# A change to a kernel

A Trainium2 kernel in Tile for eight cores. Each change is traced through the code before it is run; then its result is given, and at the end why.

## The inputs

From the reference program:

~~~python
kernel_name = 'mk_adaln_d1_jaxref_r8_4765b1'
~~~

The reference program's inputs, by name, type and shape, before any split over the cores:

~~~text
L0_attn_hidden_states: bfloat16 [8, 256, 256]
L0_attn_Wq: bfloat16 [256, 32, 64]
L0_attn_bq: bfloat16 [32, 64]
L0_attn_Wk: bfloat16 [256, 8, 64]
L0_attn_bk: bfloat16 [8, 64]
L0_attn_Wv: bfloat16 [256, 8, 64]
L0_attn_bv: bfloat16 [8, 64]
L0_attn_Wo: bfloat16 [32, 64, 256]
L0_attn_bo: bfloat16 [256]
L0_attn_sinks: bfloat16 [32]
L0_ffn_gate_w: bfloat16 [256, 64]
L0_ffn_bias: bfloat16 [64]
L0_ffn_w_gate: bfloat16 [64, 256, 96]
L0_ffn_w_up: bfloat16 [64, 256, 96]
L0_ffn_w_down: bfloat16 [64, 96, 256]
L0_ffn_ws_gate: bfloat16 [256, 96]
L0_ffn_ws_up: bfloat16 [256, 96]
L0_ffn_ws_down: bfloat16 [96, 256]
L0_c: bfloat16 [8, 256]
L0_wmod: bfloat16 [256, 1536]
~~~

## The kernel

This version passes the check below.

~~~python
import numpy as np
import ml_dtypes
from concourse import mybir
import concourse.bass as bass
A = mybir.AluOpType
F = mybir.ActivationFunctionType
X = mybir.AxisListType
bf = mybir.dt.bfloat16
f32 = mybir.dt.float32
f32r = mybir.dt.float32r
f16 = mybir.dt.float16
ALL = ("core_a", "core_b", "hbm")
G8 = [list(range(8))]
def input_shard_spec():
    return {
        "L0_attn_hidden_states": (ALL, None, None),
        "L0_c": (ALL, None),
        "L0_ffn_w_gate": (ALL, None, None),
        "L0_ffn_w_up": (ALL, None, None),
        "L0_ffn_w_down": (ALL, None, None),
    }
def _consts():
    half = 32
    inv = (1.0 / np.float32(150000.0) ** (np.arange(half, dtype=np.float32) * np.float32(2.0) / np.float32(64))).astype(np.float32)
    t = np.arange(256, dtype=np.float32)
    fr = (t[:, None] * inv[None, :]).astype(np.float32)
    cos = np.tile(np.cos(fr).T.astype(np.float32), (4, 1))
    sin = np.tile(np.sin(fr).T.astype(np.float32), (4, 1))
    rope = np.concatenate([cos, sin], 1).astype(np.float32)
    idf = np.eye(128, dtype=np.float32)
    tri = (np.arange(128)[:, None] < np.arange(128)[None, :]).astype(np.float32)
    iota = np.repeat(np.arange(48, dtype=np.float32), 8)[None, :].repeat(128, 0)
    cb = np.concatenate([tri, np.ones((128, 128), np.float32), idf, iota], 1).astype(ml_dtypes.bfloat16)
    slot = np.arange(384)
    rep = np.zeros((4, 32, 2, 3, 128), np.float32)
    for r in range(2):
        for t in range(3):
            rep[:, 8 * r + slot[128 * t:128 * t + 128] // 48, r, t, np.arange(128)] = 1
    rep = rep.reshape(128, -1).astype(ml_dtypes.bfloat16)
    srow = (slot % 48).reshape(3, 128).T.astype(np.float32)
    m = np.zeros((8, 8), np.float32)
    for r in range(8):
        m[r, :r] = 1.0 / 128
    msk = np.tile(m.reshape(1, 64), (128, 1))
    cf = np.concatenate([idf, srow, -srow, msk], 1).astype(np.float32)
    return rope, cb, rep, cf
def kernel(tc, ins, outs):
    nc = tc.nc
    out = outs[0]
    ins = {k: v[tuple(slice(None) for _ in v.shape)] for k, v in ins.items()}
    rope_n, cb_n, rep_n, cf_n = _consts()
    rope_d = nc.inline_tensor(rope_n, name="c_rope")
    cb_d = nc.inline_tensor(cb_n, name="c_bf")
    rep_d = nc.inline_tensor(rep_n, name="c_rep")
    cf_d = nc.inline_tensor(cf_n, name="c_f")
    V, S, P, T = nc.vector, nc.scalar, nc.gpsimd, nc.tensor
    with tc.sbuf_pool(name="w", bufs=1) as wp, tc.sbuf_pool(name="act", bufs=1) as ap:
        def load(name, shape, src, dt=bf, eng=None):
            t = wp.tile(shape, dt, name=name)
            (eng or nc.sync).dma_start(out=t[:], in_=src)
            return t
        wmod = ins["L0_wmod"].rearrange("(k p) n -> p k n", p=128)
        cT = load("cT", [128, 2], ins["L0_c"][0].rearrange("(k p) -> p k", p=128), eng=nc.scalar)
        xs = load("xs", [128, 2, 256], ins["L0_attn_hidden_states"][0].rearrange("(t p) m -> p t m", p=128))
        brow = wp.tile([1, 3584], bf, name="brow")
        bqv = ins["L0_attn_bq"].rearrange("(b j t) d -> b t j d", b=2, j=4)
        wm = wp.tile([128, 2, 1536], bf, name="wm")
        nc.sync.dma_start(out=wm[:, :, 0:512], in_=wmod[:, :, 0:512])
        cf = load("cf", [128, 198], cf_d[:, :], f32)
        for b in range(2):
            nc.gpsimd.dma_start(out=brow[:, 1024 * b:1024 * b + 1024].rearrange("o (t j d) -> o t j d", t=4, j=4), in_=bqv[b].unsqueeze(0))
        nc.gpsimd.dma_start(out=brow[:, 2048:2560], in_=ins["L0_attn_bk"].rearrange("h d -> (h d)").unsqueeze(0))
        wk = load("wk", [128, 2, 512], ins["L0_attn_Wk"].rearrange("(k p) h d -> p k (h d)", p=128))
        rope = load("rope", [128, 2, 256], rope_d[:, :].rearrange("p (a t) -> p a t", a=2), f32)
        wq = wp.tile([128, 2, 2, 4, 256], bf, name="wq")
        wqs = ins["L0_attn_Wq"].rearrange("(k p) (b j t) d -> p k b t j d", p=128, b=2, j=4)
        def loadq(b, t):
            for k in range(2):
                nc.sync.dma_start(out=wq[:, k, b, t].rearrange("p (j d) -> p j d", j=4), in_=wqs[:, k, b, t])
        loadq(0, 0)
        wv = load("wv", [128, 2, 512], ins["L0_attn_Wv"].rearrange("(k p) h d -> p k (h d)", p=128))
        nc.sync.dma_start(out=brow[:, 2560:3072], in_=ins["L0_attn_bv"].rearrange("h d -> (h d)").unsqueeze(0))
        loadq(0, 1)
        sink = load("sink", [128, 32], ins["L0_attn_sinks"].unsqueeze(0).to_broadcast([128, 32]))
        loadq(0, 2)
        for i in range(2):
            nc.sync.dma_start(out=brow[:, 3072 + 256 * i:3328 + 256 * i], in_=ins["L0_attn_bo"].unsqueeze(0))
        loadq(0, 3)
        for t in range(4):
            loadq(1, t)
        wo = load("wo", [128, 16, 256], ins["L0_attn_Wo"].rearrange("(c a) d m -> (a d) c m", a=2))
        nc.sync.dma_start(out=wm[:, :, 512:1536], in_=wmod[:, :, 512:1536])
        cb = load("cb", [128, 768], cb_d[:, :])
        gw = load("gw", [128, 2, 64], ins["L0_ffn_gate_w"].rearrange("(k p) e -> p k e", p=128))
        ebias = load("ebias", [128, 64], ins["L0_ffn_bias"].unsqueeze(0).to_broadcast([128, 64]))
        wsg = load("wsg", [128, 2, 96], ins["L0_ffn_ws_gate"].rearrange("(k p) f -> p k f", p=128))
        wsu = load("wsu", [128, 2, 96], ins["L0_ffn_ws_up"].rearrange("(k p) f -> p k f", p=128))
        wsd = load("wsd", [96, 256], ins["L0_ffn_ws_down"][:, :])
        rep = load("rep", [128, 6, 128], rep_d[:, :].rearrange("e (k r) -> e k r", k=6))
        weg = load("weg", [128, 8, 2, 96], ins["L0_ffn_w_gate"].rearrange("e (k p) f -> p e k f", p=128))
        weu = load("weu", [128, 8, 2, 96], ins["L0_ffn_w_up"].rearrange("e (k p) f -> p e k f", p=128))
        wed = load("wed", [96, 8, 256], ins["L0_ffn_w_down"].rearrange("e f m -> f e m"))
        idf = cf[:, 0:128]
        srow = cf[:, 128:131]
        nsrow = cf[:, 131:134]
        tri = cb[:, 0:128]
        ones_b = cb[:, 128:256]
        idb = cb[:, 256:384]
        iota48 = cb[:, 384:768].rearrange("p (s e) -> p s e", e=8)
        h2all = ap.tile([128, 8, 512], bf, name="h2all")
        posall = ap.tile([128, 8, 24], bf, name="posall")
        totall = ap.tile([128, 8, 64], bf, name="totall")
        yall = [ap.tile([128, 8, 256], bf, name="yall%d" % i) for i in range(3)]
        outall = [ap.tile([128, 8, 256], bf, name="outall%d" % i) for i in range(2)]
        pid = nc.gpsimd.partition_id()
        with tc.collective(
            replica_groups=G8,
            shared_outs=[h2all[:], posall[:], totall[:]] + [y[:] for y in yall] + [o[:] for o in outall],
            sems=7,
        ) as cc:
            with tc.psum_pool(name="psA", bufs=1) as ps, tc.sbuf_pool(name="actA", bufs=1) as apa:
                attn_and_x1(nc, tc, ap, apa, ps, ins, dict(
                    cT=cT, xs=xs, cf=cf, wm=wm, brow=brow, wk=wk, rope=rope, wq=wq, wv=wv, sink=sink, wo=wo, idf=idf,
                    idb=idb, ones_b=ones_b, pid=pid, gw=gw, ebias=ebias), out_d := {})
            with tc.psum_pool(name="psB", bufs=1) as ps, tc.sbuf_pool(name="actB", bufs=1, reuse_waits="tile") as apb:
                moe(nc, tc, apb, ps, cc, out, dict(
                    out_d, idf=idf, idb=idb, tri=tri, cb=cb, ones_b=ones_b, iota48=iota48, srow=srow, nsrow=nsrow, xs=xs,
                    wsg=wsg, wsu=wsu, wsd=wsd, rep=rep, weg=weg, weu=weu, wed=wed, h2all=h2all,
                    posall=posall, totall=totall, yall=yall, outall=outall))
def attn_and_x1(nc, tc, gp, ap, ps, ins, c, res):
    order = {mybir.EngineType.PE, mybir.EngineType.Activation, mybir.EngineType.DVE, mybir.EngineType.Pool}
    with tc.manual_schedule(engines=order):
        part2 = _attn(nc, tc, gp, ap, ps, ins, c, res)
    safe_attention(nc, tc, ap, ps, c, res["fb"], res)
    with tc.manual_schedule(engines=order):
        part2()
def safe_attention(nc, tc, ap, ps, c, a, res):
    V, S, P, T = nc.vector, nc.scalar, nc.gpsimd, nc.tensor
    idh, o, vaug, one1, brow, oT = a["idh"], a["o"], a["vaug"], a["one1"], a["brow"], a["oT"]
    nbad = nc.values_load(a["bad"][0:1, 0:1], min_val=0, max_val=8192)
    with tc.If(nbad != 0):
        msk = ap.tile([128, 2, 256], f32, name="fb_msk")
        P.memset(msk[:], 0.0)
        P.affine_select(msk[:, 0], msk[:, 0], pattern=[[-1, 256]], compare_op=A.is_ge, fill=-1e30, base=128, channel_multiplier=1)
        P.affine_select(msk[:, 1], msk[:, 1], pattern=[[1, 256]], compare_op=A.is_ge, fill=-1e30, base=0, channel_multiplier=-1)
        sinkf = ap.tile([128, 32], f32, name="fb_sink")
        V.tensor_copy(sinkf[:], c["sink"][:])
        with tc.For_i(0, 2) as b:
            with tc.For_i(0, 4) as t:
                bs, ts_ = bass.ds(b, 1), bass.ds(t, 1)
                st = {}
                for nm, idx in (("qrh", bass.ds(b * 4 + t, 1)), ("qrl", bass.ds(b * 4 + t, 1)), ("krh", bs), ("krl", bs)):
                    st[nm] = ap.tile([128, 2, 256], f16, tag="fb_" + nm, bufs=1, name="fb_" + nm)
                    V.tensor_copy(st[nm][:].rearrange("p w k -> p (w k)"), a[nm][:, idx].rearrange("p a w k -> p (a w k)"))
                for j in range(4):
                    r = slice(32 * j, 32 * j + 32)
                    sq = ps.tile([128, 2, 256], f32, tag="pj", bufs=2, name="fb_s")
                    for qt in range(2):
                        n = 0
                        for qx, kx in ((st["qrh"], st["krh"]), (st["qrl"], st["krh"]), (st["qrh"], st["krl"])):
                            for w in range(2):
                                T.matmul(sq[:, qt], qx[r, w, qt * 128:qt * 128 + 128], kx[r, w, :], start=n == 0, stop=n == 5)
                                n += 1
                    sm = ap.tile([128, 2, 256], f32, tag="fb_sm", bufs=1, name="fb_sm")
                    V.scalar_tensor_tensor(sm[:], sq[:], 0.125, msk[:], A.mult, A.add)
                    sk = ap.tile([128, 1], f32, tag="fb_sk", bufs=1, name="fb_sk")
                    V.tensor_copy(sk[:], sinkf[:, bass.ds(b * 16 + t + 4 * j, 1)])
                    mx = ap.tile([128, 2], f32, tag="fb_mx", bufs=1, name="fb_mx")
                    V.tensor_reduce(mx[:], sm[:], X.X, A.max)
                    V.tensor_scalar(mx[:], mx[:], sk[:], -1.0, A.max, A.mult)
                    den = ap.tile([128, 2], f32, tag="fb_den", bufs=1, name="fb_den")
                    se = ap.tile([128, 2], f32, tag="fb_se", bufs=1, name="fb_se")
                    for qt in range(2):
                        S.activation(sm[:, qt], sm[:, qt], F.Exp, bias=mx[:, qt:qt + 1])
                        S.activation(se[:, qt:qt + 1], sk[:], F.Exp, bias=mx[:, qt:qt + 1])
                    V.tensor_reduce(den[:], sm[:], X.X, A.add)
                    V.tensor_tensor(den[:], den[:], se[:], A.add)
                    V.reciprocal(den[:], den[:])
                    pn = ap.tile([128, 2, 256], f16, tag="fb_p", bufs=1, name="fb_p")
                    V.tensor_tensor(pn[:], sm[:], den[:].unsqueeze(2).to_broadcast([128, 2, 256]), A.mult)
                    pt = ps.tile([128, 2, 2, 128], f16, tag="av", bufs=1, name="fb_pt")
                    for kt in range(2):
                        for qt in range(2):
                            T.transpose(pt[:, kt, qt], pn[:, qt, kt * 128:kt * 128 + 128], idh[:])
                    pT = ap.tile([128, 2, 2, 128], f16, tag="fb_pT", bufs=1, name="fb_pT")
                    S.activation(pT[:], pt[:], F.Copy)
                    av = ps.tile([128, 2, 64], f32, tag="pj", bufs=2, name="fb_av")
                    for qt in range(2):
                        for kt in range(2):
                            T.matmul(av[:, qt], pT[:, kt, qt], vaug[:, kt, bass.ds(b * 4 + j, 1), 0:64].rearrange("p a b -> p (a b)"), start=kt == 0, stop=kt == 1)
                    V.tensor_copy(o[:, :, bs, j, ts_, :].rearrange("p a b c d -> p a (b c d)"), av[:])
        T.matmul(a["acc"][:], one1[:, 0:128], brow[:, 3072:3584], start=True, stop=False, skip_group_check=True)
        with tc.For_i(0, 2) as b:
            for t in (0, 2):
                po = ps.tile([128, 4, 2, 128], f16, tag="pj", bufs=2, name="fb_po")
                for j in range(4):
                    for qt in range(2):
                        T.transpose(po[:, j, qt], o[:, qt, bass.ds(b, 1), j, t:t + 2, :].rearrange("p c a d -> p (c a d)"), idh[:])
                for j in range(4):
                    S.activation(oT[:, bass.ds(b * 8 + 2 * j + t // 2, 1), :].rearrange("p a k -> p (a k)"), po[:, j].rearrange("p q k -> p (q k)"), F.Copy)
                for j in range(4):
                    ch = bass.ds(b * 8 + 2 * j + t // 2, 1)
                    for qt in range(2):
                        T.matmul(a["acc"][:, qt * 256:(qt + 1) * 256], oT[:, ch, qt * 128:(qt + 1) * 128].rearrange("p a k -> p (a k)"),
                                 c["wo"][:, ch].rearrange("p a k -> p (a k)"), start=False, stop=False, skip_group_check=True)
def _attn(nc, tc, gp, ap, ps, ins, c, res):
    V, S, P, T = nc.vector, nc.scalar, nc.gpsimd, nc.tensor
    idf = c["idf"]
    def pj(name, shape=(128, 512), dt=f32):
        return ps.tile(list(shape), dt, tag="pj", bufs=2, name=name)
    mhalf = gp.tile([128, 2], f32, name="mhalf")
    mrow = gp.tile([128, 8], f32, name="mrow")
    mmat = gp.tile([128, 8, 128], bf, name="mmat")
    hidz = gp.tile([96, 10, 128], bf, name="hidz")
    off = gp.tile([128, 8, 8], f32, name="off")
    onec = gp.tile([128, 1], f32, name="onec")
    gwf = gp.tile([128, 2, 64], f32, name="gwf")
    ebias2 = gp.tile([128, 64], f32, name="ebias2")
    modc2 = gp.tile([128, 4], f32, name="modc2")
    P.memset(mhalf[:], -0.5)
    one1 = ap.tile([1, 256], bf, name="one1")
    V.memset(one1[:], 1.0)
    wrm = ap.tile([128, 512], bf, name="wrm")
    V.memset(wrm[:], 0.0)
    wrs = ap.tile([128, 1], f32, name="wrs")
    V.memset(wrs[:], 0.0)
    S.activation(wrs[:], wrs[:], F.Exp)
    pw0 = ps.tile([128, 512], f32, tag="av", bufs=1, name="pw0")
    def warm(k, n=512):
        for _ in range(k):
            T.matmul(pw0[:, 0:n], wrm[:, 0:128], wrm[:, 0:n], start=True, stop=True)
    warm(8)
    vaug = ap.tile([128, 2, 8, 66], f16, name="vaug")
    P.memset(vaug[:, :, :, 64:66], 1.0)
    xs = c["xs"]
    st = ap.tile([128, 2, 6], f32, name="st")
    mv = ap.tile([128, 2, 2], f32, name="mv")
    ve = ap.tile([128, 2], f32, name="ve")
    rs = ap.tile([128, 2], f32, name="rs")
    xn = ap.tile([128, 2, 256], f32, name="xn")
    th = ap.tile([128, 2], f32, name="th")
    S.activation(th[:], c["cT"][:], F.Tanh, scale=0.5)
    sil = ap.tile([128, 2], f32, name="sil")
    silh = ap.tile([128, 2, 2], f16, name="silh")
    V.bn_stats(st[:, 0], xs[:, 0])
    V.scalar_tensor_tensor(sil[:], th[:], 1.0, c["cT"][:], A.add, A.mult)
    V.tensor_scalar(silh[:, :, 0], sil[:], 0.5, None, A.mult)
    V.scalar_tensor_tensor(silh[:, :, 1], sil[:], 0.5, silh[:, :, 0], A.mult, A.subtract)
    V.bn_stats(st[:, 1], xs[:, 1])
    for t in range(2):
        V.bn_aggr(mv[:, t], st[:, t])
    V.tensor_scalar(ve[:], mv[:, :, 1], 1e-5, None, A.add)
    P.tensor_tensor(rs[:], ve[:], mhalf[:], A.pow)
    pm = pj("pm")
    for i in range(4):
        n = 0
        for k in range(2):
            for hl in range(2):
                T.matmul(pm[:, i:i + 1], c["wm"][:, k, i * 128:(i + 1) * 128], silh[:, k, hl:hl + 1], start=n == 0, stop=n == 3)
                n += 1
    modc = ap.tile([128, 4], f32, name="modc")
    V.tensor_copy(modc[:, 0:2], pm[:, 0:2])
    V.tensor_scalar(modc[:, 2:4], pm[:, 2:4], 1.0, None, A.add)
    brow = c["brow"]
    pb = ps.tile([128, 512], f32, tag="acc", bufs=1, name="pb")
    for i in range(20):
        b, r = (i // 8, i % 8) if i < 16 else ((i - 16) // 2, (i - 16) % 2)
        base = (b * 1024 + (r // 2) * 256 + r % 2) if i < 16 else (2048 + 256 * b + r)
        T.matmul(pb[:, i:1 + i], brow[:, base:base + 256 - r % 2:2], one1[:, 0:1], start=True, stop=True)
    warm(1)
    bcol = ap.tile([128, 20], f32, name="bcol")
    for t in range(2):
        V.tensor_scalar(xn[:, t], xs[:, t], mv[:, t, 0:1], rs[:, t:t + 1], A.subtract, A.mult)
    hF = ap.tile([128, 2, 256], f32, name="hF")
    hh = ap.tile([128, 2, 256], f16, name="hh")
    hl = ap.tile([128, 2, 256], f16, name="hl")
    for mh in range(2):
        pt = pj("pt")
        for t in range(2):
            T.transpose(pt[:, t * 128:(t + 1) * 128], xn[:, t, mh * 128:(mh + 1) * 128], idf)
        V.tensor_scalar(hF[:, mh], pt[:, 0:256], modc[:, 2 + mh:3 + mh], modc[:, mh:mh + 1], A.mult, A.add)
        S.activation(hh[:, mh], hF[:, mh], F.Copy)
    for mh in range(2):
        V.tensor_tensor(hl[:, mh], hF[:, mh], hh[:, mh], A.subtract)
    V.tensor_copy(bcol[:], pb[:, 0:20])
    warm(2)
    sexp = ap.tile([128, 32], f32, name="sexp")
    sv = sexp[:].rearrange("p (b j t) -> p b j t", b=2, j=4)
    rope = c["rope"]
    cos, sin = rope[:, 0, :], rope[:, 1, :]
    dall = ap.tile([128, 2, 2, 4, 4], f32, name="dall")
    rall = ap.tile([128, 2, 2, 4, 4], f32, name="rall")
    o = ap.tile([128, 2, 2, 4, 4, 64], f16, name="o")
    oT = ap.tile([128, 16, 256], f16, name="oT")
    idh = ap.tile([128, 128], f16, name="idh")
    row4 = gp.tile([128, 4, 256], f32, name="row4")
    P.memset(hidz[:], 0.0)
    P.memset(off[:], 0.0)
    P.memset(onec[:], 1.0)
    P.tensor_copy(mrow[:], c["cf"][:, bass.ds(c["pid"] * 8 + 134, 8)])
    P.tensor_copy(mmat[:], mrow[:].unsqueeze(2).to_broadcast([128, 8, 128]))
    krhT, krlT = (ap.tile([128, 2, 2, 256], f16, name=n) for n in ("krh", "krl"))
    qrhT, qrlT = (ap.tile([128, 8, 2, 256], f16, name=n) for n in ("qrh", "qrl"))
    krh, krl = ([x[:, i] for i in range(2)] for x in (krhT, krlT))
    qrh, qrl = ([x[:, i] for i in range(8)] for x in (qrhT, qrlT))
    def proj(src):
        pq = pj("pq")
        for w in range(2):
            for k in range(2):
                for i, hx in enumerate((hh, hl)):
                    T.matmul(pq[:, w * 256:(w + 1) * 256], src(k)[:, w::2], hx[:, k], start=k == 0 and i == 0, stop=k == 1 and i == 1)
        return pq
    def rope_a(pq, bi):
        t1 = ap.tile([128, 2, 256], f32, tag="t1", bufs=3, name="t1")
        t2 = ap.tile([128, 2, 256], f32, tag="t2", bufs=3, name="t2")
        ev, od = pq[:, 0:256], pq[:, 256:512]
        be, bo_ = bcol[:, bi:bi + 1], bcol[:, bi + 1:bi + 2]
        V.scalar_tensor_tensor(t1[:, 0], ev, be, cos, A.add, A.mult)
        V.scalar_tensor_tensor(t2[:, 1], od, bo_, sin, A.add, A.mult)
        return t1, t2
    def rope_b(pq, bi, t1, t2):
        ev, od = pq[:, 0:256], pq[:, 256:512]
        be, bo_ = bcol[:, bi:bi + 1], bcol[:, bi + 1:bi + 2]
        V.scalar_tensor_tensor(t1[:, 1], od, bo_, cos, A.add, A.mult)
        V.scalar_tensor_tensor(t2[:, 0], ev, be, sin, A.add, A.mult)
    def rope_g(qf, t1, t2, w):
        P.tensor_tensor(qf[:, w], t1[:, w], t2[:, 1 - w], A.subtract if w == 0 else A.add)
    def split(qf, h, l):
        S.activation(h[:], qf[:], F.Copy)
        V.tensor_tensor(l[:], qf[:], h[:], A.subtract)
    def newqf():
        return ap.tile([128, 2, 256], f32, tag="qf", bufs=3, name="qf")
    def qsrc(i):
        return lambda k: c["wq"][:, k, i // 4, i % 4]
    def ksrc(b):
        return lambda k: c["wk"][:, k, 256 * b:256 * b + 256]
    def rest(pq, bi, key):
        qfs[key] = newqf()
        t1, t2 = rope_a(pq, bi)
        rope_b(pq, bi, t1, t2)
        rope_g(qfs[key], t1, t2, 0)
        rope_g(qfs[key], t1, t2, 1)
    def vproj(tt):
        pv = pj("pv")
        for k in range(2):
            T.matmul(pv[:], hh[:, k, tt * 128:(tt + 1) * 128], c["wv"][:, k], start=k == 0, stop=False)
        T.matmul(pv[:], one1[:, 0:128], brow[:, 2560:3072], start=False, stop=True)
        S.activation(vaug[:, tt, :, 0:64], pv[:].rearrange("p (g d) -> p g d", g=8), F.Copy)
    def scores(i, mid=()):
        ss = [ps.tile([128, 2, 512], f32, tag="s", bufs=2, name="s") for _ in range(2)]
        kh, kl, qh, ql = krh[i // 4], krl[i // 4], qrh[i], qrl[i]
        for kt in range(2):
            n = 0
            for kx, qx in ((kh, qh), (kl, qh), (kh, ql)):
                for w in range(2):
                    for j in range(4):
                        T.matmul(ss[j // 2][:, j % 2, kt * 256:(kt + 1) * 256], kx[32 * j:32 * j + 32, w, kt * 128:(kt + 1) * 128],
                                 qx[32 * j:32 * j + 32, w, :], start=n == 0, stop=n == 5)
                    n += 1
        ps_ = []
        for s in ss:
            p = ap.tile([128, 2, 2, 256], bf, tag="p", bufs=6, name="p")
            S.activation(p[:].rearrange("p a b c -> p (a b c)"), s[:].rearrange("p a b -> p (a b)"), F.Exp, scale=0.125)
            mask(p)
            ps_.append(p)
            if s is ss[0]:
                for f in mid:
                    f()
        return ps_
    def mask(p):
        P.affine_select(p[:, :, 0, 128:256], p[:, :, 0, 128:256], pattern=[[0, 2], [-1, 128]], compare_op=A.is_ge, fill=0.0, base=0, channel_multiplier=1)
        P.affine_select(p[:, :, 1, 0:128], p[:, :, 1, 0:128], pattern=[[0, 2], [1, 128]], compare_op=A.is_ge, fill=0.0, base=0, channel_multiplier=-1)
    def av_mm(n, p):
        b, half = n // 8, n % 2
        if half == 0:
            av = ps.tile([128, 2, 2, 65], f32, tag="av", bufs=1, name="av")
        else:
            av = pj("av1", (128, 2, 2, 65))
        for jj in range(2):
            g = 4 * b + 2 * half + jj
            for qt in range(2):
                for kt in range(2):
                    T.matmul(av[:, qt, jj, :], p[:, jj, kt, qt * 128:(qt + 1) * 128], vaug[:, kt, g, 0:65], start=kt == 0, stop=kt == 1)
        return av
    def norm(n, av):
        b, t, half = n // 8, (n // 2) % 4, n % 2
        jl = slice(2 * half, 2 * half + 2)
        V.tensor_tensor(dall[:, :, b, jl, t], av[:, :, :, 64], sv[:, b, jl, t].unsqueeze(1).to_broadcast([128, 2, 2]), A.add)
        V.reciprocal(rall[:, :, b, jl, t], dall[:, :, b, jl, t])
        V.tensor_tensor(o[:, :, b, jl, t, :], av[:, :, :, 0:64], rall[:, :, b, jl, t].unsqueeze(3).to_broadcast([128, 2, 2, 64]), A.mult)
    def trans(m, js=(0, 1, 2, 3)):
        b, t = m // 2, 2 * (m % 2)
        po = pj("po", [128, len(js), 2, 128], f16)
        for j in js:
            for qt in range(2):
                T.transpose(po[:, j - js[0], qt], o[:, qt, b, j, t:t + 2, :].rearrange("p a d -> p (a d)"), idh[:])
        c0 = 8 * b + t // 2 + 2 * js[0]
        S.activation(oT[:, c0:c0 + 2 * len(js) - 1:2, :], po[:].rearrange("p a q k -> p a (q k)"), F.Copy)
    def wo_mm(m, js=(0, 1, 2, 3)):
        b, t = m // 2, 2 * (m % 2)
        for j in js:
            ch = 8 * b + 2 * j + t // 2
            for qt in range(2):
                T.matmul(acc[:, qt * 256:(qt + 1) * 256], oT[:, ch, qt * 128:(qt + 1) * 128], c["wo"][:, ch], start=False, stop=m == 3 and j == 3, skip_group_check=True)
    def modrow(hb):
        pr = pj("pr")
        n = 0
        for k in range(2):
            for hl_ in range(2):
                T.matmul(pr[:], silb[:, k, hl_], c["wm"][:, k, 512 + hb * 512:1024 + hb * 512], start=n == 0, stop=n == 3)
                n += 1
        S.activation(row4[:, 2 * hb:2 * hb + 2], pr[:].rearrange("p (a m) -> p a m", a=2), F.Copy)
    qfs = {}
    dst = {j: (qrh[j], qrl[j]) for j in range(8)}
    dst["k"] = (krh[1], krl[1])
    def copyh(j):
        S.activation(dst[j][0], qfs[j][:], F.Copy)
    def subl(j):
        V.tensor_tensor(dst[j][1], qfs[j][:], dst[j][0], A.subtract)
    pk = proj(ksrc(0))
    pq0 = proj(qsrc(0))
    kf, qf = newqf(), newqf()
    t1, t2 = rope_a(pk, 16)
    rope_g(kf, t1, t2, 0)
    rope_b(pk, 16, t1, t2)
    rope_g(kf, t1, t2, 1)
    u1, u2 = rope_a(pq0, 0)
    rope_g(qf, u1, u2, 0)
    rope_b(pq0, 0, u1, u2)
    V.tensor_tensor(qf[:, 1], u1[:, 1], u2[:, 0], A.add)
    for w in range(2):
        S.activation(krh[0][:, w], kf[:, w], F.Copy)
    for w in (1, 0):
        S.activation(qrh[0][:, w], qf[:, w], F.Copy)
    V.tensor_tensor(krl[0], kf[:], krh[0], A.subtract)
    for w in (1, 0):
        V.tensor_tensor(qrl[0][:, w], qf[:, w], qrh[0][:, w], A.subtract)
    pq1 = proj(qsrc(1))
    vproj(0)
    rest(pq1, 2, 1)
    silb = ap.tile([128, 2, 2, 128], f16, name="silb")
    sg = ap.tile([128, 2, 256], f32, name="sg")
    gmax = ap.tile([128, 2, 256], f32, name="gmax")
    g2 = row4[:, 0:4:3]
    def prj(j):
        pq = proj(ksrc(1) if j == "k" else qsrc(j))
        rest(pq, 18 if j == "k" else 2 * j, j)
    PROJ = {0: [2], 1: [3, 4], 2: [5, "k"], 3: [6], 4: [7]}
    MID = {0: [1], 1: [2], 2: [3], 3: ["k"]}
    END = {2: [4], 3: [5], 4: [6], 5: [7]}
    SUB = {0: [1], 1: [2], 2: [3], 3: ["k"]}
    pend = {}
    for i in range(8):
        if i in (3, 5, 7):
            trans((i - 3) // 2)
        pend[i] = scores(i, [lambda j=j: copyh(j) for j in MID.get(i, [])])
        if i == 0:
            vproj(1)
            for j in SUB[0]:
                subl(j)
            prj(2)
            S.activation(sexp[:], c["sink"][:], F.Exp)
            V.tensor_copy(idh[:], idf)
            continue
        if i == 1:
            acc = ps.tile([128, 512], f32, tag="acc", bufs=1, name="acc")
            T.matmul(acc[:], one1[:, 0:128], brow[:, 3072:3584], start=True, stop=False, skip_group_check=True)
        for hlf in range(2):
            av = av_mm(2 * (i - 1) + hlf, pend[i - 1][hlf])
            norm(2 * (i - 1) + hlf, av)
        for j in SUB.get(i, []):
            subl(j)
        for j in PROJ.get(i, []):
            prj(j)
        for j in END.get(i, []):
            copyh(j)
            subl(j)
        if i in (3, 5, 7):
            wo_mm((i - 3) // 2)
        if i == 2:
            V.tensor_copy(silb[:], silh[:].unsqueeze(3).to_broadcast([128, 2, 2, 128]))
        if i == 3:
            modrow(0)
        if i == 4:
            modrow(1)
            P.tensor_scalar(row4[:, 2], row4[:, 2], 1.0, None, A.add)
        if i == 5:
            V.tensor_scalar(sg[:], g2, -0.25, None, A.min)
            V.tensor_scalar(gmax[:], g2, 0.25, None, A.max)
            V.scalar_tensor_tensor(sg[:], g2, 0.0, sg[:], A.is_lt, A.mult)
            V.scalar_tensor_tensor(gmax[:], g2, 0.0, gmax[:], A.is_ge, A.mult)
            P.tensor_tensor(g2, sg[:], gmax[:], A.add)
            P.tensor_copy(gwf[:], c["gw"][:])
            P.tensor_scalar(ebias2[:], c["ebias"][:], 2.0, None, A.mult)
            pm2 = pj("pm2")
            for i2 in range(4):
                n2 = 0
                for k in range(2):
                    for hl_ in range(2):
                        T.matmul(pm2[:, i2:i2 + 1], c["wm"][:, k, 768 + i2 * 128:768 + (i2 + 1) * 128], silh[:, k, hl_:hl_ + 1], start=n2 == 0, stop=n2 == 3)
                        n2 += 1
            V.tensor_copy(modc2[:, 0:2], pm2[:, 0:2])
            V.tensor_scalar(modc2[:, 2:4], pm2[:, 2:4], 1.0, None, A.add)
    wtile = ps.tile([128, 512], f32, tag="s", bufs=2, name="wtile")
    def warm2(n):
        for _ in range(n):
            T.matmul(wtile[:], idh[:], c["wo"][:, 0:2].rearrange("p a b -> p (a b)"), start=True, stop=True)
    av = av_mm(14, pend[7][0])
    norm(14, av)
    warm2(1)
    av = av_mm(15, pend[7][1])
    warm2(1)
    trans(3, (0, 1))
    norm(15, av)
    warm2(1)
    wo_mm(3, (0, 1))
    okd = ap.tile([128, 64], f32, name="okd")
    dflat = dall[:].rearrange("p a b j t -> p (a b j t)")
    V.tensor_scalar(okd[:], dflat, 1e30, None, A.is_le)
    V.scalar_tensor_tensor(okd[:], dflat, 1e-30, okd[:], A.is_ge, A.mult)
    okc = ap.tile([128, 1], f32, name="okc")
    V.tensor_reduce(okc[:], okd[:], X.X, A.add)
    trans(3, (2, 3))
    pbad = pj("pbad", (1, 1))
    T.matmul(pbad[:], okc[:], onec[:], start=True, stop=True)
    bad = ap.tile([1, 1], mybir.dt.int32, name="bad")
    V.tensor_scalar(bad[:], pbad[:], -1.0, 8192.0, A.mult, A.add)
    wo_mm(3, (2, 3))
    res["fb"] = dict(bad=bad, idh=idh, o=o, vaug=vaug, one1=one1, brow=brow, krh=krhT, krl=krlT, qrh=qrhT, qrl=qrlT, acc=acc, trans=trans, wo_mm=wo_mm, oT=oT)
    x1 = gp.tile([128, 2, 256], f32, name="x1")
    ga = row4[:, 0]
    st = ap.tile([128, 2, 6], f32, name="st2")
    mv = gp.tile([128, 2, 2], f32, name="mv2")
    ve = ap.tile([128, 2], f32, name="ve2")
    rs = gp.tile([128, 2], f32, name="rs2")
    def x1m(t):
        V.tensor_tensor(x1[:, t], acc[:, t * 256:(t + 1) * 256], ga, A.mult)
    def x1a(t):
        V.tensor_tensor(x1[:, t], x1[:, t], xs[:, t], A.add)
    def aggr(t):
        V.bn_aggr(mv[:, t], st[:, t])
    def vep(t):
        V.tensor_scalar(ve[:, t:t + 1], mv[:, t, 1:2], 1e-5, None, A.add)
        P.tensor_tensor(rs[:, t:t + 1], ve[:, t:t + 1], mhalf[:, 0:1], A.pow)
    def part2():
        warm2(9)
        x1m(0)
        x1a(0)
        V.bn_stats(st[:, 0], x1[:, 0])
        x1m(1)
        aggr(0)
        x1a(1)
        vep(0)
        V.bn_stats(st[:, 1], x1[:, 1])
        aggr(1)
        vep(1)
        res.update(mv=mv, rs=rs)
    res["x1"] = x1
    res["row4"] = row4
    res.update(mhalf=mhalf, mmat=mmat, hidz=hidz, off=off, onec=onec, gwf=gwf, ebias2=ebias2, modc2=modc2, acc=acc)
    return part2
def moe(nc, tc, ap, ps, cc, out, c):
    with tc.manual_schedule(engines={mybir.EngineType.PE}):
        _moe(nc, tc, ap, ps, cc, out, c)
def _moe(nc, tc, ap, ps, cc, out, c):
    V, S, P, T = nc.vector, nc.scalar, nc.gpsimd, nc.tensor
    row4, idf, idb, xs, acc = c["row4"], c["idf"], c["idb"], c["xs"], c["acc"]
    sem_h, sem_p, sem_y0, sem_y1, sem_y2, sem_o0, sem_o1 = cc.sems
    sem_y = (sem_y0, sem_y1, sem_y2)
    def bank(tag, shape, dt=f32, bufs=1, name="bk"):
        if tag in ("a", "b2"):
            tag, bufs = "a", 6
        return ps.tile(shape, dt, tag=tag, bufs=bufs, name=name)
    x1 = c["x1"]
    mv, rs = c["mv"], c["rs"]
    wt = bank("px1", [128, 384], name="wt")
    def warm(n):
        for _ in range(n):
            T.matmul(wt[:], c["ones_b"], c["cb"][:, 384:768], start=True, stop=True)
    xn = ap.tile([128, 2, 256], f32, name="xn2")
    h2 = ap.tile([128, 2, 256], f32, name="h2")
    h2b = ap.tile([128, 2, 256], bf, name="h2b")
    h2T = ap.tile([128, 2, 256], f32, name="h2T")
    h2Tb = ap.tile([128, 2, 256], bf, name="h2Tb")
    for t in range(2):
        V.tensor_scalar(xn[:, t], x1[:, t], mv[:, t, 0:1], rs[:, t:t + 1], A.subtract, A.mult)
        P.tensor_tensor(h2[:, t], xn[:, t], row4[:, 2], A.mult)
        P.tensor_tensor(h2b[:, t], h2[:, t], row4[:, 1], A.add)
    modc2 = c["modc2"]
    for t in range(2):
        pt = bank("a", [128, 2, 128], bufs=2, name="pt2")
        for mh in range(2):
            T.transpose(pt[:, mh], xn[:, t, mh * 128:(mh + 1) * 128], idf)
        S.activation(h2T[:, 0, t * 128:(t + 1) * 128], pt[:, 0], F.Identity, bias=modc2[:, 0:1], scale=modc2[:, 2:3])
        V.tensor_scalar(h2T[:, 1, t * 128:(t + 1) * 128], pt[:, 1], modc2[:, 3:4], modc2[:, 1:2], A.mult, A.add)
    warm(2)
    cc.remote_dma_broadcast_einops(c["h2all"][:], h2b[:].rearrange("p t m -> p (t m)"), remote_sem=sem_h, repeat="R p f -> S p R f")
    P.tensor_copy(h2Tb[:], h2T[:])
    pl = bank("b2", [128, 2, 64], name="pl")
    for t in range(2):
        for k in range(2):
            T.matmul(pl[:, t], h2T[:, k, t * 128:(t + 1) * 128], c["gwf"][:, k], start=k == 0, stop=k == 1)
    th = ap.tile([128, 2, 64], f32, name="thr")
    S.activation(th[:], pl[:], F.Tanh, scale=0.5)
    sb = ap.tile([128, 2, 64], f32, name="sb")
    V.tensor_tensor(sb[:], th[:], c["ebias2"][:].unsqueeze(1).to_broadcast([128, 2, 64]), A.add)
    sc = ap.tile([128, 2, 64], f32, name="sc")
    P.tensor_scalar(sc[:], th[:], 0.5, 0.5, A.mult, A.add)
    sb3 = sb[:].rearrange("p t (g i) -> p (t g) i", i=8)
    m1 = ap.tile([128, 16], f32, name="m1")
    V.tensor_reduce(m1[:], sb3, X.X, A.max)
    eq = ap.tile([128, 16, 8], f32, name="eq")
    V.tensor_tensor(eq[:], sb3, m1[:].unsqueeze(2).to_broadcast([128, 16, 8]), A.is_equal)
    V.scalar_tensor_tensor(eq[:], eq[:], -1e30, sb3, A.mult, A.add)
    gs = ap.tile([128, 16], f32, name="gs")
    V.tensor_reduce(gs[:], eq[:], X.X, A.max)
    V.tensor_tensor(gs[:], gs[:], m1[:], A.add)
    g8 = ap.tile([128, 2, 8], f32, name="g8")
    pen = ap.tile([128, 16], f32, name="pen")
    for t in range(2):
        V.max(g8[:, t], gs[:, t * 8:t * 8 + 8])
    for t in range(2):
        V.tensor_scalar(pen[:, t * 8:t * 8 + 8], gs[:, t * 8:t * 8 + 8], g8[:, t, 3:4], -1e30, A.is_lt, A.mult)
    V.tensor_tensor(eq[:], sb3, pen[:].unsqueeze(2).to_broadcast([128, 16, 8]), A.add)
    e8 = ap.tile([128, 2, 8], f32, name="e8")
    sel = ap.tile([128, 2, 64], bf, name="sel")
    eqt = eq[:].rearrange("p (t g) i -> p t (g i)", t=2)
    for t in range(2):
        V.max(e8[:, t], eqt[:, t])
    for t in range(2):
        V.tensor_scalar(sel[:, t], eqt[:, t], e8[:, t, 5:6], None, A.is_ge)
    warm(18)
    pp = bank("a", [128, 3, 64], bufs=2, name="pp")
    T.matmul(pp[:, 0], c["tri"], sel[:, 0], start=True, stop=True)
    T.matmul(pp[:, 1], c["tri"], sel[:, 1], start=True, stop=False)
    T.matmul(pp[:, 1], c["ones_b"], sel[:, 0], start=False, stop=True)
    T.matmul(pp[:, 2], c["ones_b"], sel[:, 0], start=True, stop=False)
    T.matmul(pp[:, 2], c["ones_b"], sel[:, 1], start=False, stop=True)
    uns = ap.tile([128, 2, 64], f32, name="uns")
    V.tensor_scalar(uns[:], sel[:], -300.0, 300.0, A.mult, A.add)
    msg = ap.tile([128, 8, 3, 8], bf, name="msg")
    tot = ap.tile([128, 64], bf, name="tot")
    S.activation(tot[:], pp[:, 2], F.Copy)
    V.tensor_tensor(msg[:, :, 0:2, :].rearrange("p s a e -> p a s e"), pp[:, 0:2].rearrange("p a (s e) -> p a s e", e=8),
                    uns[:].rearrange("p a (s e) -> p a s e", e=8), A.add)
    V.tensor_copy(msg[:, :, 2, :], pp[:, 2].rearrange("p (s e) -> p s e", e=8))
    cc.remote_dma_broadcast_einops(c["posall"][:], msg[:].rearrange("p s a e -> p s (a e)"), remote_sem=sem_p, rearrange="R p S f -> S p R f")
    cc.remote_dma_broadcast_einops(c["totall"][:], tot[:], remote_sem=sem_p, repeat="R p f -> S p R f")
    w = ap.tile([128, 2, 64], f32, name="w")
    P.tensor_tensor(w[:], sc[:], sel[:], A.mult)
    ws = ap.tile([128, 2], f32, name="ws")
    V.tensor_reduce(ws[:], w[:], X.X, A.add)
    V.reciprocal(ws[:], ws[:])
    pw = ap.tile([128, 2, 2, 4, 32], bf, name="pw")
    P.memset(pw[:], 0.0)
    for t in range(2):
        V.tensor_scalar(pw[:, 1, t, :, 0:16], w[:, t].rearrange("p (j e) -> p j e", j=4), ws[:, t:t + 1], 2.5, A.mult, A.mult)
    psg = bank("b2", [96, 2, 256], name="psg")
    for k in range(2):
        T.matmul(psg[:, 0], c["wsg"][:, k], h2Tb[:, k], start=k == 0, stop=k == 1)
    for k in range(2):
        T.matmul(psg[:, 1], c["wsu"][:, k], h2Tb[:, k], start=k == 0, stop=k == 1)
    warm(6)
    cc.wait_inc(sem_p, 32, acquire=[c["posall"][:], c["totall"][:]])
    pof = bank("b2", [128, 64], name="pof")
    for r in range(8):
        T.matmul(pof[:], c["mmat"][:, r], c["totall"][:, r], start=r == 0, stop=r == 7)
    ssg = ap.tile([96, 256], f32, name="ssg")
    S.activation(ssg[:], psg[:, 0], F.Tanh, scale=0.5)
    V.scalar_tensor_tensor(ssg[:], ssg[:], 1.0, psg[:, 0], A.add, A.mult)
    hs = ap.tile([96, 256], bf, name="hs")
    V.scalar_tensor_tensor(hs[:], ssg[:], 0.5, psg[:, 1], A.mult, A.mult)
    warm(4)
    pa = c["posall"][:].rearrange("p r (a e) -> p r a e", a=3)
    off, off2 = c["off"], ap.tile([128, 8, 8], f32, name="off2")
    tt = pa[:, :, 2]
    V.tensor_copy(off[:, 1], tt[:, 0])
    V.tensor_tensor(off[:, 2:8], tt[:, 1:7], tt[:, 0:6], A.add)
    V.tensor_copy(off2[:, 0:3], off[:, 0:3])
    V.tensor_tensor(off2[:, 3:8], off[:, 3:8], off[:, 1:6], A.add)
    V.tensor_tensor(off2[:, 5:8], off2[:, 5:8], off2[:, 1:4], A.add)
    pos = ap.tile([128, 8, 2, 8], bf, name="pos")
    V.tensor_tensor(pos[:], pa[:, :, 0:2], off2[:].unsqueeze(2).to_broadcast([128, 8, 2, 8]), A.add)
    msgv = msg[:, :, 0:2, :].rearrange("p s a e -> p a s e").rearrange("p a (j s2) e -> p a j s2 e", j=4)
    ppw = bank("a", [128, 2, 256], bf, bufs=2, name="ppw")
    pwT = ap.tile([128, 2, 256], bf, name="pwT")
    C = ap.tile([128, 24, 256], bf, name="C")
    srow, rep = c["srow"], c["rep"]
    kts = [(k, r) for k in range(3) for r in (0, 2, 4, 6, 1, 3, 5, 7)]
    def cmm(lo, hi):
        pcs = []
        for i in range(lo, hi):
            k, r = kts[i]
            j = r // 2
            pc = bank("a", [128, 2, 256], name="pc")
            T.matmul(pc[:].rearrange("p a b -> p (a b)"), rep[32 * j:32 * j + 32, 3 * (r % 2) + k], pwT[32 * j:32 * j + 32].rearrange("p a b -> p (a b)"), start=True, stop=True)
            pcs.append((k, r, pc))
        return pcs
    def cev(pcs, npool=0):
        for n, (k, r, pc) in enumerate(pcs):
            wc = ap.tile([128, 256], bf, tag="wc", bufs=4, name="wc")
            S.activation(wc[:], pc[:, 1], F.Copy)
            if n < npool:
                oh = ap.tile([128, 256], bf, tag="oh", bufs=3, name="oh")
                S.activation(oh[:], pc[:, 0], F.Square, bias=c["nsrow"][:, k:k + 1])
                S.activation(oh[:], oh[:], F.Relu, bias=c["onec"][:], scale=-1.0)
                P.tensor_tensor(C[:, 3 * r + k], oh[:], wc[:], A.mult)
            else:
                V.scalar_tensor_tensor(C[:, 3 * r + k], pc[:, 0], srow[:, k:k + 1], wc[:], A.is_equal, A.mult)
    cc.wait_inc(sem_h, 16, acquire=[c["h2all"][:]])
    px = [bank("px%d" % i, [128, 48, 8], name="px%d" % i) for i in range(2)]
    D = []
    def mkD(r):
        d = ap.tile([128, 2, 48, 8], bf, tag="D", bufs=8, name="D")
        for t in range(2):
            V.tensor_tensor(d[:, t], pos[:, r, t].unsqueeze(1).to_broadcast([128, 48, 8]), c["iota48"], A.is_equal)
        D.append(d)
    def disp(r):
        for t in range(2):
            for mh in range(2):
                T.matmul(px[mh][:], c["h2all"][:, r, t * 256 + mh * 128:t * 256 + (mh + 1) * 128], D[r][:, t], start=r == 0 and t == 0, stop=r == 7 and t == 1)
    for r in range(8):
        mkD(r)
        if r == 1:
            for t in range(2):
                V.tensor_tensor(pw[:, 0, t, :, 0:16].rearrange("p j (s e) -> p j s e", e=8), msgv[:, t],
                                pof[:].rearrange("p (j s e) -> p j s e", j=4, e=8), A.add)
    disp(0)
    for i in range(2):
        for t in range(2):
            T.transpose(ppw[:, i, t * 128:(t + 1) * 128], pw[:, i, t].rearrange("p j e -> p (j e)"), idb)
    S.activation(pwT[:], ppw[:], F.Copy)
    for r in range(1, 8):
        disp(r)
        if r in (3, 4, 5, 6):
            cev(cmm(2 * r - 6, 2 * r - 4), npool=r in (3, 5))
    xe = ap.tile([128, 2, 8, 48], bf, name="xe")
    V.tensor_copy(xe[:, 0], px[0][:].rearrange("p s e -> p e s"))
    S.activation(xe[:, 1], px[1][:].rearrange("p s e -> p e s"), F.Copy)
    fin = [bank("px%d" % t, [128, 256], name="fin%d" % t) for t in range(2)]
    for t in range(2):
        T.matmul(fin[t][:], hs[:, t * 128:(t + 1) * 128], c["wsd"][:], start=True, stop=False)
    hidz = c["hidz"]
    pieces = []
    for k in range(3):
        for e in range(8):
            lo, hi = max(128 * k, 48 * e), min(128 * k + 128, 48 * e + 48)
            if lo < hi:
                pieces.append((k, e, lo, hi))
    ym = [ap.tile([128, 256], bf, name="ym%d" % i) for i in range(3)]
    pgs = []
    for hf in range(2):
        pg = bank("a", [96, 2, 4, 48], name="pg")
        for e4 in range(4):
            e = hf * 4 + e4
            for i, wt_ in enumerate((c["weg"], c["weu"])):
                for k in range(2):
                    T.matmul(pg[:, i, e4], wt_[:, e, k], xe[:, k, e], start=k == 0, stop=k == 1)
        pgs.append(pg)
    def gate(hf):
        pg = pgs[hf]
        sgt = ap.tile([96, 4, 48], f32, tag="sgt", bufs=2, name="sgt")
        S.activation(sgt[:], pg[:, 0], F.Tanh, scale=0.5)
        V.scalar_tensor_tensor(sgt[:], sgt[:], 1.0, pg[:, 0], A.add, A.mult)
        for n, (k, e, lo, hi) in enumerate(pieces):
            if e // 4 == hf:
                V.scalar_tensor_tensor(hidz[:, n, lo - 128 * k:hi - 128 * k], sgt[:, e % 4, lo - 48 * e:hi - 48 * e], 0.5,
                                       pg[:, 1, e % 4, lo - 48 * e:hi - 48 * e], A.mult, A.mult)
    def ydown(k):
        py = bank("a", [128, 256], name="py")
        mine = [(n, e) for n, (k2, e, lo, hi) in enumerate(pieces) if k2 == k]
        for q, (n, e) in enumerate(mine):
            T.matmul(py[:], hidz[:, n], c["wed"][:, e], start=q == 0, stop=q == len(mine) - 1)
        if k == 1:
            V.tensor_copy(ym[k][:], py[:])
        else:
            S.activation(ym[k][:], py[:], F.Copy)
        cc.remote_dma_broadcast_einops(c["yall"][k][:], ym[k][:], remote_sem=sem_y[k], repeat="R p f -> S p R f")
    def comb(k):
        cc.wait_inc(sem_y[k], 16, acquire=[c["yall"][k][:]])
        for t in range(2):
            for r in range(8):
                T.matmul(fin[t][:], C[:, 3 * r + k, t * 128:(t + 1) * 128], c["yall"][k][:, r], start=False, stop=k == 2 and r == 7)
    gate(0)
    pc2 = cmm(8, 10)
    ydown(0)
    gate(1)
    cev(pc2)
    ydown(1)
    ydown(2)
    cev(cmm(10, 12))
    cev(cmm(12, 16), npool=1)
    cev(cmm(16, 20), npool=1)
    comb(0)
    cev(cmm(20, 24), npool=1)
    comb(1)
    comb(2)
    ob = [ap.tile([128, 256], bf, name="ob%d" % t) for t in range(2)]
    of = ap.tile([128, 2, 256], f32, name="of")
    for t in range(2):
        V.tensor_tensor(of[:, t], fin[t][:], row4[:, 3], A.mult)
        V.tensor_tensor(ob[t][:], of[:, t], x1[:, t], A.add)
        cc.remote_dma_broadcast_einops(c["outall"][t][:], ob[t][:], remote_sem=(sem_o0, sem_o1)[t], repeat="R p f -> S p R f")
    for t in range(2):
        cc.wait_inc((sem_o0, sem_o1)[t], 16, acquire=[c["outall"][t][:]])
        nc.sync.dma_start(out=out[:, t * 128:(t + 1) * 128, :].rearrange("r p m -> p r m"), in_=c["outall"][t][:])
~~~

## The check

Each version is built for the chip and then run in the instruction-level simulator with its race detector on. The run must end, and the outputs must be finite and agree with the reference within bounds. A version can fail by a data race, a semaphore race, a deadlock, NaN or inf, wrong values, a read of memory that it has not written, or a refusal by the build. The simulator fills memory that was never written with NaN and refuses most reads of bytes that still belong to an earlier tile. Tile gives a tile its slot at its first write; tiles of one tag take their slots in the order in which the code first writes them, while other ready work may be reordered; a deadlock over slots is found when the kernel is built.

## Change 1, to the kernel above

~~~diff
--- before.py
+++ after.py
@@ -32,17 +32,20 @@
     iota = np.repeat(np.arange(48, dtype=np.float32), 8)[None, :].repeat(128, 0)
     cb = np.concatenate([tri, np.ones((128, 128), np.float32), idf, iota], 1).astype(ml_dtypes.bfloat16)
     slot = np.arange(384)
-    rep = np.zeros((4, 32, 2, 3, 128), np.float32)
+    e, cs = slot // 48, slot % 48 - 24
+    rep = np.zeros((2, 64, 2, 3, 128), np.float32)
     for r in range(2):
         for t in range(3):
-            rep[:, 8 * r + slot[128 * t:128 * t + 128] // 48, r, t, np.arange(128)] = 1
-    rep = rep.reshape(128, -1).astype(ml_dtypes.bfloat16)
-    srow = (slot % 48).reshape(3, 128).T.astype(np.float32)
+            q = slice(128 * t, 128 * t + 128)
+            for row, v in ((0, 0 * cs + 1), (16, 6 * cs), (32, 0 * cs - 3)):
+                rep[:, row + 8 * r + e[q], r, t, np.arange(128)] = v[q]
+    rep = rep.reshape(128, -1).astype(np.float16)
+    bcol = (-3 * cs * cs).reshape(3, 128).T.astype(np.float32)
     m = np.zeros((8, 8), np.float32)
     for r in range(8):
         m[r, :r] = 1.0 / 128
     msk = np.tile(m.reshape(1, 64), (128, 1))
-    cf = np.concatenate([idf, srow, -srow, msk], 1).astype(np.float32)
+    cf = np.concatenate([idf, bcol, 0 * bcol, msk], 1).astype(np.float32)
     return rope, cb, rep, cf
 def kernel(tc, ins, outs):
     nc = tc.nc
@@ -96,13 +99,12 @@
         wsg = load("wsg", [128, 2, 96], ins["L0_ffn_ws_gate"].rearrange("(k p) f -> p k f", p=128))
         wsu = load("wsu", [128, 2, 96], ins["L0_ffn_ws_up"].rearrange("(k p) f -> p k f", p=128))
         wsd = load("wsd", [96, 256], ins["L0_ffn_ws_down"][:, :])
-        rep = load("rep", [128, 6, 128], rep_d[:, :].rearrange("e (k r) -> e k r", k=6))
+        rep = load("rep", [128, 6, 128], rep_d[:, :].rearrange("e (k r) -> e k r", k=6), dt=f16)
         weg = load("weg", [128, 8, 2, 96], ins["L0_ffn_w_gate"].rearrange("e (k p) f -> p e k f", p=128))
         weu = load("weu", [128, 8, 2, 96], ins["L0_ffn_w_up"].rearrange("e (k p) f -> p e k f", p=128))
         wed = load("wed", [96, 8, 256], ins["L0_ffn_w_down"].rearrange("e f m -> f e m"))
         idf = cf[:, 0:128]
-        srow = cf[:, 128:131]
-        nsrow = cf[:, 131:134]
+        bcol = cf[:, 128:131]
         tri = cb[:, 0:128]
         ones_b = cb[:, 128:256]
         idb = cb[:, 256:384]
@@ -124,7 +126,7 @@
                     idb=idb, ones_b=ones_b, pid=pid, gw=gw, ebias=ebias), out_d := {})
             with tc.psum_pool(name="psB", bufs=1) as ps, tc.sbuf_pool(name="actB", bufs=1, reuse_waits="tile") as apb:
                 moe(nc, tc, apb, ps, cc, out, dict(
-                    out_d, idf=idf, idb=idb, tri=tri, cb=cb, ones_b=ones_b, iota48=iota48, srow=srow, nsrow=nsrow, xs=xs,
+                    out_d, idf=idf, idb=idb, tri=tri, cb=cb, ones_b=ones_b, iota48=iota48, bcol=bcol, xs=xs,
                     wsg=wsg, wsu=wsu, wsd=wsd, rep=rep, weg=weg, weu=weu, wed=wed, h2all=h2all,
                     posall=posall, totall=totall, yall=yall, outall=outall))
 def attn_and_x1(nc, tc, gp, ap, ps, ins, c, res):
@@ -651,10 +653,10 @@
     ws = ap.tile([128, 2], f32, name="ws")
     V.tensor_reduce(ws[:], w[:], X.X, A.add)
     V.reciprocal(ws[:], ws[:])
-    pw = ap.tile([128, 2, 2, 4, 32], bf, name="pw")
+    pw = ap.tile([128, 2, 4, 64], f16, name="pw")
     P.memset(pw[:], 0.0)
     for t in range(2):
-        V.tensor_scalar(pw[:, 1, t, :, 0:16], w[:, t].rearrange("p (j e) -> p j e", j=4), ws[:, t:t + 1], 2.5, A.mult, A.mult)
+        V.tensor_scalar(pw[:, t, :, 0:16], w[:, t].rearrange("p (j e) -> p j e", j=4), ws[:, t:t + 1], 2.5, A.mult, A.mult)
     psg = bank("b2", [96, 2, 256], name="psg")
     for k in range(2):
         T.matmul(psg[:, 0], c["wsg"][:, k], h2Tb[:, k], start=k == 0, stop=k == 1)
@@ -681,32 +683,22 @@
     V.tensor_tensor(off2[:, 5:8], off2[:, 5:8], off2[:, 1:4], A.add)
     pos = ap.tile([128, 8, 2, 8], bf, name="pos")
     V.tensor_tensor(pos[:], pa[:, :, 0:2], off2[:].unsqueeze(2).to_broadcast([128, 8, 2, 8]), A.add)
-    msgv = msg[:, :, 0:2, :].rearrange("p s a e -> p a s e").rearrange("p a (j s2) e -> p a j s2 e", j=4)
-    ppw = bank("a", [128, 2, 256], bf, bufs=2, name="ppw")
-    pwT = ap.tile([128, 2, 256], bf, name="pwT")
-    C = ap.tile([128, 24, 256], bf, name="C")
-    srow, rep = c["srow"], c["rep"]
-    kts = [(k, r) for k in range(3) for r in (0, 2, 4, 6, 1, 3, 5, 7)]
-    def cmm(lo, hi):
-        pcs = []
-        for i in range(lo, hi):
-            k, r = kts[i]
-            j = r // 2
-            pc = bank("a", [128, 2, 256], name="pc")
-            T.matmul(pc[:].rearrange("p a b -> p (a b)"), rep[32 * j:32 * j + 32, 3 * (r % 2) + k], pwT[32 * j:32 * j + 32].rearrange("p a b -> p (a b)"), start=True, stop=True)
-            pcs.append((k, r, pc))
-        return pcs
-    def cev(pcs, npool=0):
-        for n, (k, r, pc) in enumerate(pcs):
-            wc = ap.tile([128, 256], bf, tag="wc", bufs=4, name="wc")
-            S.activation(wc[:], pc[:, 1], F.Copy)
-            if n < npool:
-                oh = ap.tile([128, 256], bf, tag="oh", bufs=3, name="oh")
-                S.activation(oh[:], pc[:, 0], F.Square, bias=c["nsrow"][:, k:k + 1])
-                S.activation(oh[:], oh[:], F.Relu, bias=c["onec"][:], scale=-1.0)
-                P.tensor_tensor(C[:, 3 * r + k], oh[:], wc[:], A.mult)
+    ptmp = ap.tile([128, 2, 64], f32, name="ptmp")
+    ppw = bank("a", [128, 2, 256], f16, name="ppw")
+    pwT = ap.tile([128, 2, 256], f16, name="pwT")
+    C = ap.tile([128, 3, 2, 2, 2, 256], f16, name="C")
+    bcol, rep, idh = c["bcol"], c["rep"], c["fb"]["idh"]
+    def cgroup(g, eng=(0, 1)):
+        k, par = g // 2, g % 2
+        pcs = [bank("a", [128, 2, 256], name="pc") for _ in range(2)]
+        for hb in range(2):
+            for half in range(2):
+                T.matmul(pcs[half][:, hb], rep[64 * half:64 * half + 64, 3 * par + k], pwT[64 * half:64 * half + 64, hb], start=True, stop=True)
+        for half in range(2):
+            if eng[half]:
+                V.tensor_scalar(C[:, k, par, half], pcs[half][:], bcol[:, k:k + 1], 0.0, A.add, A.max)
             else:
-                V.scalar_tensor_tensor(C[:, 3 * r + k], pc[:, 0], srow[:, k:k + 1], wc[:], A.is_equal, A.mult)
+                S.activation(C[:, k, par, half], pcs[half][:], F.Relu, bias=bcol[:, k:k + 1])
     cc.wait_inc(sem_h, 16, acquire=[c["h2all"][:]])
     px = [bank("px%d" % i, [128, 48, 8], name="px%d" % i) for i in range(2)]
     D = []
@@ -722,24 +714,26 @@
     for r in range(8):
         mkD(r)
         if r == 1:
-            for t in range(2):
-                V.tensor_tensor(pw[:, 0, t, :, 0:16].rearrange("p j (s e) -> p j s e", e=8), msgv[:, t],
-                                pof[:].rearrange("p (j s e) -> p j s e", j=4, e=8), A.add)
-    disp(0)
-    for i in range(2):
-        for t in range(2):
-            T.transpose(ppw[:, i, t * 128:(t + 1) * 128], pw[:, i, t].rearrange("p j e -> p (j e)"), idb)
-    S.activation(pwT[:], ppw[:], F.Copy)
-    for r in range(1, 8):
+            V.tensor_tensor(ptmp[:].rearrange("p a (s e) -> p a s e", e=8), msg[:, :, 0:2, :].rearrange("p s a e -> p a s e"),
+                            pof[:].rearrange("p (s e) -> p s e", e=8).unsqueeze(1).to_broadcast([128, 2, 8, 8]), A.add)
+            P.tensor_scalar(pw[:, :, :, 16:32], ptmp[:].rearrange("p t (j e) -> p t j e", j=4), 64.0, -24.0, A.min, A.add)
+            P.tensor_tensor(pw[:, :, :, 32:48], pw[:, :, :, 16:32], pw[:, :, :, 16:32], A.mult)
+    for r in range(8):
         disp(r)
-        if r in (3, 4, 5, 6):
-            cev(cmm(2 * r - 6, 2 * r - 4), npool=r in (3, 5))
+        if r == 2:
+            for hb in range(2):
+                for t in range(2):
+                    T.transpose(ppw[:, hb, t * 128:(t + 1) * 128], pw[:, t, 2 * hb:2 * hb + 2].rearrange("p j e -> p (j e)"), idh[:])
+            S.activation(pwT[:], ppw[:], F.Copy)
+        if r == 5:
+            cgroup(0)
     xe = ap.tile([128, 2, 8, 48], bf, name="xe")
     V.tensor_copy(xe[:, 0], px[0][:].rearrange("p s e -> p e s"))
     S.activation(xe[:, 1], px[1][:].rearrange("p s e -> p e s"), F.Copy)
     fin = [bank("px%d" % t, [128, 256], name="fin%d" % t) for t in range(2)]
     for t in range(2):
         T.matmul(fin[t][:], hs[:, t * 128:(t + 1) * 128], c["wsd"][:], start=True, stop=False)
+    cgroup(1)
     hidz = c["hidz"]
     pieces = []
     for k in range(3):
@@ -780,21 +774,18 @@
         cc.wait_inc(sem_y[k], 16, acquire=[c["yall"][k][:]])
         for t in range(2):
             for r in range(8):
-                T.matmul(fin[t][:], C[:, 3 * r + k, t * 128:(t + 1) * 128], c["yall"][k][:, r], start=False, stop=k == 2 and r == 7)
+                T.matmul(fin[t][:], C[:, k, r % 2, r // 2 % 2, r // 4, t * 128:(t + 1) * 128], c["yall"][k][:, r], start=False, stop=k == 2 and r == 7)
     gate(0)
-    pc2 = cmm(8, 10)
+    cgroup(2, (0, 0))
     ydown(0)
     gate(1)
-    cev(pc2)
+    cgroup(3)
     ydown(1)
     ydown(2)
-    cev(cmm(10, 12))
-    cev(cmm(12, 16), npool=1)
-    cev(cmm(16, 20), npool=1)
-    comb(0)
-    cev(cmm(20, 24), npool=1)
-    comb(1)
-    comb(2)
+    cgroup(4)
+    cgroup(5)
+    for k in range(3):
+        comb(k)
     ob = [ap.tile([128, 256], bf, name="ob%d" % t) for t in range(2)]
     of = ap.tile([128, 2, 256], f32, name="of")
     for t in range(2):
~~~

### Trace

1. Hunks in order.
- `_consts`: `rep` becomes `(2, 64, 2, 3, 128)` fp16 with rows 0, 16 and 32; `srow` and `-srow` become `bcol` and zeros.
- `kernel`: `rep` is loaded with `dt=f16`; `bcol=cf[:, 128:131]` is passed to `moe`.
- `_moe`, gate weights: `pw` becomes `[128, 2, 4, 64]` f16.
- `_moe`, C building: `ptmp`, f16 `ppw`, `pwT` and `C`, and `cgroup` replace `cmm`/`cev`; `idh` comes from `c["fb"]["idh"]`; tag `a` is used in pairs.
- `_moe`, dispatch loop: `ptmp` and two Pool writes into `pw` at r == 1, transposes at r == 2, `cgroup(0)` at r == 5.
- `comb` takes new indices into `C`; the group order changes.

2. Are the constants well formed? In `rep[:, row + 8 * r + e[q], r, t, np.arange(128)] = v[q]` the advanced indices are adjacent, so the target is (2, 128) and `v[q]` is 128 long. The rows reach 32+8+7 = 47 of 64. The reshape gives 128 x 768, and the load views that as six groups of 128. Values 1, 6*cs in -144..138, and -3 are exact in fp16. `cf` is still 128+3+3+64 = 198 columns, so the `pid * 8 + 134` slice is unchanged. Closed.

3. Does the formula select a slot? The row sum is w + 6*cs*d - 3*d², and the bias adds -3*cs², giving w - 3(d-cs)². With d == cs this is w; otherwise it is at most 2.5 - 3, which max or Relu turns into 0. An unselected token has a position of at least about 300, clipped to 64, so d = 40 while cs ends at 23. A position of 48 or more gives d of at least 24, also no match. d² is at most 1600, exact in fp16. Intermediate sums stay in the thousands and accumulate in fp32, so w loses about 1e-4 to 1e-3. Closed on values.

4. Do the indices agree? `pw[:, t, j]` holds ranks 2j and 2j+1, eight columns each. The transpose of `2 * hb:2 * hb + 2` puts j%2 at partition 64*(j%2). For r = 0: par 0, half 0, hb 0. For r = 3: j = 1, par 1, half 1, hb 0. For r = 7: j = 3, par 1, half 1, hb 1. `C[:, k, r % 2, r // 2 % 2, r // 4]` reads exactly these. Columns 48:64 are zero from `P.memset(pw[:], 0.0)`, matching zero rows of `rep`.

5. Are the operands legal? Pool touches only `ptmp` and `pw`, both SBUF. The `ptmp` add has one PSUM input, `pof`. The transpose has f16 input, identity and output, with even contiguous runs. The `C` x `yall` matmul mixes f16 and bf16, as `oT` x `wo` already does in executed code. ScalarE and VectorE read the fp32 PSUM tile and write SBUF.

6. Do two row tiles share a bank? K = 64 operands start at partitions 0 and 64. The Trainium skill's PSUM page makes different row tiles writing one bank at once an error. Each half writes its own `pcs[half]`, 2*256*4 = 2048 bytes, one bank. The second `start=True` in a bank clears bits only, and nothing accumulates there. Closed.

7. Can tag `a` run out? There are six slots. After `cgroup(1)` takes two and `pgs` two, `cgroup(2)` takes two more. `ydown(0)` needs one released by the evacuation in `cgroup(1)`, already emitted. `cgroup(3)` can take the other and the bank freed by `gate(0)` or `gate(1)`, both emitted before it. The later groups each carry their own evacuation. No cycle over these banks.

8. Who owns `idh` at its new read? It is made by `idh = ap.tile([128, 128], f16, name="idh")` in `_attn`, where `ap` is `apa`, the pool `actA`. It is written by `V.tensor_copy(idh[:], idf)`. The block `with ... tc.sbuf_pool(name="actA", bufs=1) as apa:` ends before `psB` and `actB` open. The transposes at r == 2 execute inside `actB`. Values needed later, such as `mmat`, `hidz`, `off` and `row4`, come from `gp`; `idh` does not. The name still resolves through `out_d["fb"]`, so Python raises no KeyError.

9. Is the retained handle harmless? `actB` may take the bytes freed by `actA`. Its tiles before the transposes include `xn2`, `h2`, `h2T`, `pw`, `pos` and up to eight `D` buffers of 1536 bytes each. All eight `mkD` calls are emitted before `disp(0)`, so much of the area can be rewritten before the read. Whether one lands on the 256 bytes of `idh` needs the allocator's layout, which is not printed. If per-tile releases count this late reader, the overlapping writer could wait instead: with a late `D`, the transposes need only D0 to D2 and the wait could resolve; with an earlier tile it could be a cycle. Nothing in the code keeps `idh` alive, and no line rewrites it in `actB`.

10. Remaining places. `pof` is read at r == 1 before `ppw` needs another slot. `sem_y` waits keep their counts and order, so no wait lost its increment. The old `acc` is unpacked in `_moe` but never read, unlike `idh`.

11. The arithmetic, banks and slots hold. The leading fault is the read of `idh` after its pool has closed, where the bytes belong to the next pool's tiles. A stale or foreign read is the likeliest report. A refusal at build or a slot deadlock is possible, and a pass remains possible if those bytes stay untouched and the access is tolerated.

Verdict before the run: it reads memory that it has not written, or goes out of bounds (chance of passing: 22 in 100).

### Result

The version deadlocked.

~~~text
concourse.bass_interp.DeadlockException: Deadlock detected!
Core 0, ins I-1630, BassTilePoolBoundary (release boundary of pool actA) from kernel.py::123 deadlocked waiting for instruction I-1826, InstMatmult from kernel.py::726 to complete in instruction I-1630
Core 0, ins I-1630, BassTilePoolBoundary (release boundary of pool actA) from kernel.py::123 deadlocked waiting for instruction I-1827, InstMatmult from kernel.py::726 to complete in instruction I-1630
Core 0, ins I-1630, BassTilePoolBoundary (release boundary of pool actA) from kernel.py::123 deadlocked waiting for instruction I-2110, BassTileRelease from test.py::544 to start in instruction I-1630
Core 0, ins I-1635, BassTilePoolBoundary (alloc boundary of pool actB) from kernel.py::127 deadlocked waiting for instruction I-1630, BassTilePoolBoundary (release boundary of pool actA) from kernel.py::123 to start in instruction I-1635
Core 0, ins I-1646, InstTensorScalarPtr from kernel.py::588 deadlocked waiting for instruction I-1635, BassTilePoolBoundary (alloc boundary of pool actB) from kernel.py::127 to complete in instruction I-1646
Core 0, ins I-1647, InstTensorTensor from kernel.py::589 deadlocked waiting for instruction I-1635, BassTilePoolBoundary (alloc boundary of pool actB) from kernel.py::127 to complete in instruction I-1647
Core 0, ins I-1647, InstTensorTen
~~~

## Trying a fix

Step 8 found the place: release boundary I-1630 of actA waits for matmuls I-1826 and I-1827 (line 726, the `idh` transposes). Boundary I-1635 of actB waits for I-1630, and I-1646 (588) for I-1635. `idh` must come from `gp`. The message is cut.

~~~diff
--- before.py
+++ after.py
@@ -295,5 +295,5 @@
     o = ap.tile([128, 2, 2, 4, 4, 64], f16, name="o")
     oT = ap.tile([128, 16, 256], f16, name="oT")
-    idh = ap.tile([128, 128], f16, name="idh")
+    idh = gp.tile([128, 128], f16, name="idh")
     row4 = gp.tile([128, 4, 256], f32, name="row4")
     P.memset(hidz[:], 0.0)
~~~

`gp` stays open through `_moe`, so the late transposes no longer hold back the release of `actA`. `idh` is the only tile taken from `fb`. The 256 bytes per partition move out of `actA`; beside `actB` they are outweighed by the removed `wc` and `oh` buffers. The deadlock may have hidden a fault in the f16 arithmetic or in the pairs of tag `a`, but the counts in steps 3, 4 and 7 hold. Chance of passing: 88 in 100.

The patched version passed the check.

The run confirms that moving `idh` to `gp` clears the deadlock and that it hid no second fault that the check can find; the patched version was not run on a chip. The patch cures the fault for the check, gives up nothing of the change, and no other place needs it. Two wordings are too strong: "must come from `gp`", since `w` stays open too, and "the only tile taken from `fb`", true in `_moe` but not in `safe_attention`.

## Why change 1 failed

Tile's release of a tile depends on all its accessors, and the message shows a pool's release boundary waiting for late readers of one of its tiles. Here those readers also need `pw`, a tile of the pool that opens only behind that boundary, so the cycle closes. Before the change the transposes of `pw` in `_moe` used `idb`, a slice of `cb` from pool `w`, and `idh` was read only in the attention phase.

On a chip. The build stops while the instructions are being ordered, so no program exists and nothing reaches a chip.

The trace in hindsight. Step 8 found the place, but step 9 went wrong: "Whether one lands on the 256 bytes of `idh` needs the allocator's layout, which is not printed." It assumed that the late read leaves `actA` free to close, so that only the bytes mattered. The late transposes belong to the release of `idh`, so the cycle follows whatever the addresses. The order of the pools is in the printed `with` blocks, and that the opening of `actB` waits for the closing of `actA` is in the message. For the same reason step 9's "Nothing in the code keeps `idh` alive" is false: the late transposes keep it alive.

Step 9 did name a cycle, but tied it to an overlapping earlier tile, and took a late `D` as resolvable; so it found the deadlock only in part. The message shows the wait at the boundary, ahead of the first `actB` writes. Step 11 therefore ranked a stale read first, and wrongly left a pass open.

Step 7 closed with "No cycle over these banks"; the printed part of the message names none there, and the patched version keeps that code and passes. Step 10 holds.

To carry over. When a change makes a later phase read a tile made in an earlier phase's pool, check which pool owns it: if the opening of the later pool waits for that pool's release and the late reader also needs a tile of the later pool, the release waits for the reader and the reader for the opening, so nothing can go on.
